# A change to a kernel

A Trainium2 kernel in raw Bass. Each change is traced through the code before it is run; then its result is given, and at the end why.

## The inputs

From the reference program:

~~~python
kernel_name = 'mk_recurrent_d1_jaxref_r8_478c8e'
~~~

The reference program's inputs, by name, type and shape:

~~~text
L0_attn_x: float32 [1, 2048, 128]
L0_attn_Wq: float32 [128, 128]
L0_attn_bq: float32 [128]
L0_attn_Wk: float32 [128, 128]
L0_attn_bk: float32 [128]
L0_attn_Wv: float32 [128, 128]
L0_attn_bv: float32 [128]
L0_attn_Wo: float32 [128, 128]
L0_attn_bo: float32 [128]
L0_attn_rel_emb: float32 [32, 16]
L0_ffn_router_w: float32 [16, 128]
L0_ffn_router_b: float32 [16]
L0_ffn_w1: float32 [16, 256, 128]
L0_ffn_w2: float32 [16, 128, 256]
L0_ffn_w3: float32 [16, 256, 128]
L0_ffn_ln_g: float32 [16, 128]
L0_ffn_ln_b: float32 [16, 128]
~~~

## The kernel

This version passes the check below. Parts that the changes do not touch are left out, as marked.

~~~python
from contextlib import ExitStack
import numpy as np
import concourse.bass as bass
from concourse import mybir
F32 = mybir.dt.float32
BF16 = mybir.dt.bfloat16
I32 = mybir.dt.int32
U32 = mybir.dt.uint32
ALU = mybir.AluOpType
ACT = mybir.ActivationFunctionType
AX = mybir.AxisListType
P = 128
N = 2048
D = 128
H = 16
HD = D // H
T = N // P
QC = 4
CH = QC * P
C = T // QC
GH = 4
G = H // GH
PARTS = 3
PROD = PARTS * PARTS * HD
ROWS = PROD + PARTS
BUCKETS = 32
MAX_DISTANCE = 128
SCALE = HD ** -0.5
SPAN = 3 * P
MASKED = -3.0e38
EPS = 1e-5
VW = 16
COLS = P // GH
SAFE_SUM = 1.0e30
E = 16
FF = 256
TOP = 2
SLOT_TILES = N * TOP // P + E - 1
LOOP_TILES = 48
MADE_TILES = LOOP_TILES + 4
NB = 4
WROW = 2 * FF + FF + 2 * D
def interleaved(c):
    far = [j for j in range(QC * (c + 1)) if j < QC * c - 1]
    near = [j for j in range(QC * (c + 1)) if j >= QC * c - 1]
    order = []
    while far or near:
        order += far[:1] + near[:1]
        far, near = far[1:], near[1:]
    return order
STEPS = [(c, j) for c in range(C) for j in interleaved(c)]
FIRST_STEP = [min(u for u, (c, _) in enumerate(STEPS) if c == k) for k in range(C)]
LAST_STEP = [max(u for u, (c, _) in enumerate(STEPS) if c == k) for k in range(C)]
NS = len(STEPS)
PAIRS = GH // 2
BIASED = [(c, j) for c, j in STEPS if j >= QC * c - 1]
PRIME = 4
ST_BUFS = 3
P_BUFS = 2
# ... lines 60 to 73 left out
    def __init__(self, engine, sem):
        self.engine, self.sem, self.base, self.done = engine, sem, 0, 0
    def did(self, instruction):
        instruction.then_inc(self.sem, 1)
        self.done += 1
    def wait(self):
        self.engine.wait_ge(self.sem, self.base + self.done)
    def round(self, index, size):
        self.start, self.size, self.base, self.done = self.base + self.done, size, self.base + self.done + index * size, 0
    def rounds_end(self, count):
        assert self.done == self.size, (self.done, self.size)
        self.base, self.done = self.start + count * self.size, 0
def build(nc, x, w_t, bqk, rows, rel, router_t, experts, hot, mask, ident, tri, iota, partition, ones, out):
    ctx = ExitStack()
    def sb(name, shape, dt=F32):
        return ctx.enter_context(nc.sbuf_tensor(name, shape, dt))
    def sem(name):
        return ctx.enter_context(nc.semaphore(name))
    parts_dram = nc.dram_tensor("parts_dram", [2, H, PARTS, HD, N], BF16).ap()
    shift_dram = nc.dram_tensor("shift_dram", [2, PARTS, GH * T, P], BF16).ap()
    bias_dram = nc.dram_tensor("bias_dram", [H, SPAN], F32).ap()
    slots_in = nc.dram_tensor("slots_in", [MADE_TILES * P, D], F32).ap()
    slots_out = nc.dram_tensor("slots_out", [LOOP_TILES * P, D], F32).ap()
    with ctx:
# ... lines 98 to 118 left out
        aug = [sb(f"aug{b}", [P, 2, GH, N], BF16) for b in range(2)]
# ... lines 120 to 144 left out
        before = spare[:, 3 * T * E:3 * T * E + (T + 1) * E].rearrange("p (t e) -> p t e", e=E)
        work = sb("work", [P, 10240])
        qkT = work[:, 0:2 * N].rearrange("p (s n) -> p s n", s=2)
        x_sb = work[:, 2 * N:3 * N].rearrange("p (t d) -> p t d", d=D)
        qk_part = work[:, 2 * N:2 * N + PARTS * N].bitcast(BF16).rearrange("p (s a n) -> p s a n", s=2, a=PARTS)
        prob = [work[:, b * GH * CH:(b + 1) * GH * CH].rearrange("p (h n) -> p h n", h=GH) for b in range(P_BUFS)]
        expert_w = [work[:, b * WROW:(b + 1) * WROW] for b in range(NB)]
        slot_x = [work[:, NB * WROW + b * D:NB * WROW + (b + 1) * D] for b in range(NB)]
        at = NB * WROW + NB * D
        slot_xT = [work[:, at + b * P:at + (b + 1) * P] for b in range(NB)]
        at += NB * P
        gate = [work[:, at + b * FF:at + (b + 1) * FF] for b in range(2)]
        at += 2 * FF
        hidden = [work[:, at + b * FF:at + (b + 1) * FF] for b in range(2)]
        at += 2 * FF
        slot_y = [work[:, at + b * D:at + (b + 1) * D] for b in range(NB)]
# ... lines 161 to 168 left out
        tiles_e = sb("tiles_e", [P, E])
        start_e = sb("start_e", [P, E + 1])
        slot_f = sb("slot_f", [P, TOP, T])
        slot_i = sb("slot_i", [P, TOP, T], I32)
        wrow_f = sb("wrow_f", [P, MADE_TILES])
        wrow_i = sb("wrow_i", [P, MADE_TILES], I32)
        wrow_now = sb("wrow_now", [P, NB], I32)
        weight = sb("weight", [P, TOP, T])
        e2 = sb("e2", [P, T])
        e2p1 = sb("e2p1", [P, T])
        y_st6 = sb("y_st6", [P, 6])
        y_mv = sb("y_mv", [P, 2, 2])
        y_rstd = sb("y_rstd", [P, 2])
        y_eps = sb("y_eps", [P, 1])
        y_norm = sb("y_norm", [P, D])
        y_gain = sb("y_gain", [P, D])
        ps = ctx.enter_context(nc.psum_tensor("ps", [P, 8, CH], F32))
        pair_ps = [ps[:, 2 * b:2 * b + 2, :] for b in range(ST_BUFS)]
        out_ps = ps[:, 6, :]
        misc_ps = ps[:, 7, :]
        x_in = [sem(f"x_in{c}") for c in range(C)]
        consts_in = sem("consts_in")
        x_again_in = sem("x_again_in")
        weights_in = sem("weights_in")
        aug_ones_in = sem("aug_ones_in")
        dve_done = sem("dve_done")
        pool_done = sem("pool_done")
        one_row_set = sem("one_row_set")
        stats_ready = sem("stats_ready")
        rstd_ready = sem("rstd_ready")
        xn_ready = sem("xn_ready")
        xT_in_psum = sem("xT_in_psum")
# ... lines 201 to 215 left out
        slots_ready = sem("slots_ready")
# ... lines 217 to 220 left out
        PRE_PROJ = 3 * C
        CONSTS = 7
        WEIGHTS = 4
        def attention_sems(tag):
            names = ("aug_in v_ready shift_ready shift_out shift_in scores_ready biased probs_ready "
                     "pv_done out_copied misc_ready misc_free out_done").split()
            return {n: sem(f"{tag}_{n}") for n in names}
        att = attention_sems("att")
# ... lines 229 to 235 left out
        passed = sem("passed")
        o_transposed = sem("o_transposed")
        oT_ready = sem("oT_ready")
        y_in_psum = sem("y_in_psum")
        attended_ready = sem("attended_ready")
        idx_ready = sem("idx_ready")
        expert_in = [sem(f"expert_in{b}") for b in range(NB)]
        slot_x_in = [sem(f"slot_x_in{b}") for b in range(NB)]
        slot_xT_in_psum = sem("slot_xT_in_psum")
        slot_xT_ready = sem("slot_xT_ready")
        up_in_psum = sem("up_in_psum")
        gate_ready = sem("gate_ready")
        hidden_ready = sem("hidden_ready")
# ... lines 249 to 252 left out
        slot_y_out = [sem(f"slot_y_out{b}") for b in range(NB)]
# ... lines 254 to 258 left out
        MISC_G = T + 1 + C
# ... lines 260 to 264 left out
        def apart(engine):
            engine.sem_inc(passed, 1)
        def pe_window(s, b, tile, uses):
            nc.tensor.wait_ge(s["misc_free"], PRIME + uses)
            for h in range(GH):
                cols = slice(tile * P, (tile + 1) * P)
                last = nc.tensor.matmul(misc_ps[:, h * P:(h + 1) * P], aug[b][0:PROD, 0, h, cols],
                                        aug[b][0:PROD, 1, h, cols], start=True, stop=True)
            last.then_inc(s["misc_ready"], 1)
        def pe_shift(s, uses):
            nc.tensor.wait_ge(s["misc_free"], PRIME + uses)
            nc.tensor.wait_ge(s["shift_ready"], 1 + 2 * s["groups_shifted"])
            apart(nc.tensor)
            nc.tensor.transpose(misc_ps[0:GH * T, 0:P], neg_max[:, :], ident_sb[:, :]).then_inc(s["misc_ready"], 1)
        def pe_out_turn(s, q, c, uses):
            nc.tensor.wait_ge(s["out_copied"], PRIME + q + 1)
            nc.tensor.wait_ge(s["misc_free"], PRIME + uses)
            for t in range(QC):
                last = nc.tensor.transpose(misc_ps[:, t * P:(t + 1) * P], o_sb[c % 2][:, t * P:(t + 1) * P],
                                           ident_sb[:, :])
            last.then_inc(s["misc_ready"], 1)
        def pe_pv(s, g, b, u):
            c, j = STEPS[u]
            first = max(j, QC * c)
            col = (first - QC * c) * P
            n = CH - col
            if u in FIRST_STEP:
                nc.tensor.wait_ge(s["out_copied"], PRIME + g * C + c)
            nc.tensor.wait_ge(s["probs_ready"], PRIME + g * (PAIRS * NS) + PAIRS * (u + 1))
            for h in range(GH):
                last = nc.tensor.matmul(out_ps[h * COLS:h * COLS + VW, col:CH], v_aug[b][:, j, h, :],
                                        prob[u % P_BUFS][:, h, 0:n], start=(u in FIRST_STEP), stop=(u in LAST_STEP),
                                        skip_group_check=True)
            last.then_inc(s["pv_done"], 1)
        def pe_group(s, g, b, prepare):
            misc = s["misc_first"] + g * s["misc_group"]
            used = 0
            s["groups_shifted"] = g + 1
            nc.tensor.wait_ge(s["aug_in"], 16 * AUG_DMAS * (g + 1))
            nc.tensor.wait_ge(s["shift_in"], 16 * (g + 1))
            nc.tensor.wait_ge(s["v_ready"], g + 1)
            for u, (c, j) in enumerate(STEPS):
                first = max(j, QC * c)
                n = (QC * (c + 1) - first) * P
                for pair in range(PAIRS):
                    k = PAIRS * u + pair
                    freed = k - ST_BUFS + 1 if k >= ST_BUFS else [-1, 0, -2][k]
                    nc.tensor.wait_ge(s["probs_ready"], PRIME + g * (PAIRS * NS) + freed)
                    for i in range(2):
                        h = 2 * pair + i
                        nc.tensor.matmul(pair_ps[k % ST_BUFS][:, i, 0:n], aug[b][0:ROWS, 1, h, j * P:(j + 1) * P],
                                         aug[b][0:ROWS, 0, h, first * P:first * P + n],
                                         start=True, stop=True).then_inc(s["scores_ready"], 1)
                if u:
                    pe_pv(s, g, b, u - 1)
                if prepare and u in window_at:
                    tile = window_at[u]
                    if tile == 0:
# ... lines 323 to 333 left out
        def act_group(s, g, b):
            for u, (c, j) in enumerate(STEPS):
                n = (QC * (c + 1) - max(j, QC * c)) * P
                for pair in range(PAIRS):
                    k = PAIRS * u + pair
                    if (c, j) in BIASED:
                        nc.scalar.wait_ge(s["biased"], g * (GH * len(BIASED)) + GH * BIASED.index((c, j)) + 2 * (pair + 1))
                    else:
                        nc.scalar.wait_ge(s["scores_ready"], PRIME + g * (GH * NS) + 2 * (k + 1))
# ... lines 343 to 346 left out
        def dve_window(s, steps, head, tile, uses):
            nc.vector.wait_ge(s["misc_ready"], uses + 1)
            steps.did(nc.vector.tensor_tensor(scored[:, :].rearrange("p (h k) -> p h k", h=GH),
                                              misc_ps[:, :].rearrange("p (h k) -> p h k", h=GH),
                                              bias_pm[:, bass.ds(head, GH), 0:P], ALU.add))
            steps.wait()
            nc.vector.reduce_max(row_max[:, :, tile:tile + 1], scored[:, :].rearrange("p (h k) -> p h k", h=GH),
                                 AX.X).then_inc(s["misc_free"], 1)
# ... lines 355 to 370 left out
        def dve_out_copy(s, g, c):
            nc.vector.wait_ge(s["pv_done"], PRIME + g * NS + LAST_STEP[c] + 1)
            nc.vector.tensor_copy(o_sb[c % 2][:, :], out_ps[:, :]).then_inc(s["out_copied"], 1)
        def dve_out_norm(s, steps, head, c, uses):
            nc.vector.wait_ge(s["misc_ready"], uses + 1)
            view = misc_ps[:, :].rearrange("p (t h v) -> p t h v", t=QC, h=GH)
            tiles = slice(QC * c, QC * c + QC)
            nc.vector.tensor_copy(l_all[:, tiles, bass.ds(head, GH)], view[:, :, :, HD])
            steps.did(nc.vector.reciprocal(l_rcp[:, :, :], view[:, :, :, HD]))
            steps.wait()
            to = o_all[:, tiles, bass.ds(head * HD, GH * HD)].rearrange("p t (h d) -> p t h d", h=GH)
            for t in range(QC):
                last = nc.vector.tensor_tensor(to[:, t], view[:, t, :, 0:HD],
                                               l_rcp[:, t, :].unsqueeze(2).to_broadcast([P, GH, HD]), ALU.mult)
            last.then_inc(s["misc_free"], 1)
# ... lines 386 to 413 left out
        DVE_WINDOW = 1
        DVE_SHIFT = 1 + 2 * (PARTS - 1)
        DVE_GROUP = T * DVE_WINDOW + DVE_SHIFT + C
        def pool_v(s, b, head):
            nc.gpsimd.tensor_copy(v_aug[b][:, :, :, 0:HD],
                                  v_all[:, :, bass.ds(head * HD, GH * HD)].rearrange("p t (h d) -> p t h d", h=GH)
                                  ).then_inc(s["v_ready"], 1)
        def sync_aug(s, b, head):
            first = head * HD * N
            for kp in range(PARTS):
                row = kp * PARTS * HD
                q_rows = bass.AP(parts_dram.tensor, PARTS * first, [[N, PARTS * HD], [PARTS * HD * N, GH], [1, N]])
                nc.sync.dma_start(aug[b][row:row + PARTS * HD, 0, :, :], q_rows).then_inc(s["aug_in"], 16)
                for qp in range(PARTS):
                    k_rows = bass.AP(parts_dram.tensor, PARTS * (P * N + first) + kp * HD * N,
                                     [[N, HD], [PARTS * HD * N, GH], [1, N]])
                    nc.sync.dma_start(aug[b][row + qp * HD:row + (qp + 1) * HD, 1, :, :], k_rows
                                      ).then_inc(s["aug_in"], 16)
        def sync_shift(s, b, done):
            nc.sync.wait_ge(s["shift_ready"], 2 * (done + 1))
            nc.sync.dma_start(shift_dram[b].rearrange("a g n -> g a n"), shift_p[:, :, :]).then_inc(s["shift_out"], 16)
            nc.sync.wait_ge(s["shift_out"], 16 * (done + 1))
            nc.sync.dma_start(aug[b][PROD:ROWS, 0, :, :].rearrange("p h n -> p (h n)"),
                              shift_dram[b].rearrange("a g n -> a (g n)")).then_inc(s["shift_in"], 16)
        AUG_DMAS = PARTS * (1 + PARTS)
        def next_head(n, half):
            return (2 * n + 1) * GH if half == 0 else 2 * GH
        MAX_UNITS = [(t, k) for t in range(T) for k in range(t // QC + 1)]
        def pe_maxima(s, g, b):
            nc.tensor.wait_ge(s["aug_in"], 16 * AUG_DMAS * (g + 1))
            nc.tensor.wait_ge(s["probs_ready"], PRIME + g * (PAIRS * NS))
            for v, (t, k) in enumerate(MAX_UNITS):
                n = (min(QC * (k + 1), t + 1) - QC * k) * P
                nc.tensor.wait_ge(exact_max_free, PRIME + g * len(MAX_UNITS) + v)
                for h in range(GH):
                    last = nc.tensor.matmul(ps[:, h, 0:n], aug[b][0:PROD, 0, h, t * P:(t + 1) * P],
                                            aug[b][0:PROD, 1, h, k * CH:k * CH + n], start=True, stop=True)
                last.then_inc(exact_max_ready, 1)
        def dve_maxima(steps, g, head):
            for v, (t, k) in enumerate(MAX_UNITS):
                tiles = range(QC * k, min(QC * (k + 1), t + 1))
                nc.vector.wait_ge(exact_max_ready, g * len(MAX_UNITS) + v + 1)
                for tile in tiles:
                    if tile >= t - 1:
# ... lines 458 to 463 left out
                if k == t // QC:
                    nc.vector.wait_ge(exact_max_free, PRIME + g * len(MAX_UNITS) + v + 1)
                    steps.did(nc.vector.reduce_max(row_max[:, :, t:t + 1], part_max[:, :, 0:k + 1], AX.X))
            steps.wait()
        DVE_MAXIMA = sum(tile >= t - 1 for t, k in MAX_UNITS for tile in range(QC * k, min(QC * (k + 1), t + 1))) + T
        att["misc_first"], att["misc_group"] = T + 1, MISC_G
        exact["misc_first"], exact["misc_group"] = 1, C + 1
        def redo_needed(engine):
            engine.wait_ge(redo_known, 1)
            return engine.value_load(redo[0:1, 0:1], min_val=0, max_val=1)
        block = ctx.enter_context(nc.Block())
        @block.sync
        def _(sync):
            sync.dma_start(ident_sb[:, :], ident).then_inc(consts_in, 16)
            for c in range(C):
                tokens = x[c * CH:(c + 1) * CH, :].rearrange("(t p) d -> p t d", p=P)
                sync.dma_start(x_sb[:, QC * c:QC * (c + 1), :], tokens).then_inc(x_in[c], 16)
            sync.dma_start(w_sb[:, :, :], w_t).then_inc(weights_in, 16)
            sync.dma_start(bqk_sb[:, :], bqk).then_inc(weights_in, 16)
            sync.dma_start(row_sb[:, :], rows).then_inc(weights_in, 16)
            sync.dma_start(router_sb[:, :], router_t).then_inc(weights_in, 16)
            for b in range(2):
                sync.dma_start(aug[b][PROD:ROWS, 1, :, :].rearrange("p h n -> p (h n)"), ones).then_inc(aug_ones_in, 16)
            sync.wait_ge(zeros_set, 1)
            for s in range(0, MADE_TILES, 2):
                sync.dma_start(slots_in[s * P:(s + 2) * P, :].rearrange("(t p) d -> p t d", p=P),
                               zeros[:, :].rearrange("p (t d) -> p t d", t=2)).then_inc(slots_zeroed, 16)
            sync.wait_ge(bias_rows_ready, 1)
            sync.dma_start(bias_dram, bias_rows).then_inc(bias_rows_out, 16)
# ... lines 493 to 495 left out
            for side in range(2):
                for a in range(PARTS):
                    sync.wait_ge(parts_ready, side * PARTS + a + 1)
                    rows_a = bass.AP(parts_dram.tensor, (side * P * PARTS + a * HD) * N,
                                     [[PARTS * HD * N, H], [N, HD], [1, N]])
                    sync.dma_start(rows_a, qk_part[:, side, a, :]).then_inc(parts_out, 16)
            sync.wait_ge(parts_out, 16 * 2 * PARTS)
            sync_aug(att, 0, 0)
            sync_shift(att, 0, 0)
            sync.wait_ge(slots_ready, 1)
            with sync.Fori(0, G // 2) as n:
                for half in range(2):
                    g = 2 * n + half
                    sync.wait_ge(att["scores_ready"], PRIME + g * (GH * NS))
                    sync_aug(att, 1 - half, next_head(n, half))
                    sync_shift(att, 1 - half, g + 1)
            sync.wait_ge(att["aug_in"], 16 * AUG_DMAS * (G + 1))
            sync.wait_ge(att["shift_in"], 16 * (G + 1))
            with sync.If(redo_needed(sync)):
                with sync.Fori(0, G) as g:
# ... lines 516 to 518 left out
                sync.wait_ge(exact["aug_in"], 16 * AUG_DMAS * G)
                sync.wait_ge(exact["shift_in"], 16 * G)
            sync.wait_ge(slots_filled, 16 * TOP * T)
            sync.wait_ge(attended_ready, C)
            for s in range(NB):
                sync.dma_start(slot_x[s], slots_in[s * P:(s + 1) * P, :]).then_inc(slot_x_in[s], 16)
            with sync.Fori(0, LOOP_TILES // NB) as n:
                for i in range(NB):
                    s = n * NB + i
                    sync.wait_ge(slot_xT_in_psum, s + 1)
                    sync.dma_start(slot_x[i], slots_in[bass.ds((s + NB) * P, P), :]).then_inc(slot_x_in[i], 16)
                    sync.wait_ge(slot_y_ready, PRIME + s + 1)
                    sync.dma_start(slots_out[bass.ds(s * P, P), :], slot_y[i]).then_inc(slot_y_out[i], 16)
            sync.wait_ge(slot_y_ready, PRIME + LOOP_TILES)
            sync.dma_start(x_again, x.rearrange("(t p) d -> p t d", p=P)).then_inc(x_again_in, 16)
            for c in range(C):
                sync.wait_ge(result_ready, c + 1)
                sync.dma_start(out[c * CH:(c + 1) * CH, :].rearrange("(t p) d -> p t d", p=P),
                               mixed[:, QC * c:QC * (c + 1), :]).then_inc(result_out, 16)
            sync.wait_ge(result_out, 16 * C)
        @block.gpsimd
        def _(pool):
            steps = Steps(nc.gpsimd, pool_done)
            nc.gpsimd.memset(zeros[:, :], 0.0).then_inc(zeros_set, 1)
            nc.gpsimd.memset(one_row[:, :], 1.0).then_inc(one_row_set, 1)
            steps.did(nc.gpsimd.memset(neg_half[:, :], -0.5))
            pool.wait_ge(stats_ready, T)
            steps.did(nc.gpsimd.tensor_scalar(var_eps[:, :], mv[:, :, 1], EPS, None, ALU.add))
            steps.wait()
            nc.gpsimd.tensor_tensor(rstd[:, :], var_eps[:, :], neg_half[:, :], ALU.pow).then_inc(rstd_ready, 1)
            nc.gpsimd.memset(v_aug[0][:, :, :, :], 1.0).then_inc(v_ones_set, 1)
            pool.wait_ge(proj_ready, PRE_PROJ)
            nc.gpsimd.memset(v_aug[1][:, :, :, :], 1.0).then_inc(v_ones_set, 1)
            pool.wait_ge(v_ones_set, 2)
            pool_v(att, 0, 0)
            pool.wait_ge(slots_zeroed, 16 * (MADE_TILES // 2))
            pool.wait_ge(slots_ready, 1)
            for t in range(T):
                for k in range(TOP):
                    pool.indirect_dma_start(
                        out=slots_in[:, :], out_offset=bass.IndirectOffsetOnAxis(ap=slot_i[:, k, t:t + 1], axis=0),
                        in_=xn[:, t, :], in_offset=None).then_inc(slots_filled, 16)
            with pool.Fori(0, G // 2) as n:
                for half in range(2):
                    g = 2 * n + half
                    pool.wait_ge(att["pv_done"], PRIME + g * NS)
                    apart(pool)
                    pool_v(att, 1 - half, next_head(n, half))
            pool.wait_ge(att["v_ready"], G + 1)
            with pool.If(redo_needed(pool)):
                with pool.Fori(0, G) as g:
                    pool.wait_ge(exact["pv_done"], PRIME + g * NS)
                    apart(pool)
                    pool_v(exact, 0, g * GH)
                pool.wait_ge(exact["pv_done"], PRIME + G * NS)
            pool.wait_ge(attended_ready, C)
            def fetch(s, b):
                nc.gpsimd.tensor_copy(wrow_now[:, b:b + 1], wrow_i[:, bass.ds(s, 1)]).then_inc(idx_ready, 1)
                pool.wait_ge(idx_ready, s + 1)
                apart(pool)
                pool.indirect_dma_start(
                    out=expert_w[b], out_offset=None, in_=experts[:, :],
                    in_offset=bass.IndirectOffsetOnAxis(ap=wrow_now[:, b:b + 1], axis=0)).then_inc(expert_in[b], 16)
            for s in range(2):
                fetch(s, s)
            with pool.Fori(0, LOOP_TILES // NB) as n:
                for i in range(NB):
                    s = n * NB + i
                    pool.wait_ge(slot_y_ready, PRIME + s - 1)
                    apart(pool)
                    fetch(s + 2, (i + 2) % NB)
                    pool.wait_ge(y_stats_ready, s + 1)
                    apart(pool)
                    nc.gpsimd.tensor_scalar(y_eps[:, :], y_mv[:, i % 2, 1:2], EPS, None, ALU.add).then_inc(y_rstd_ready, 1)
                    pool.wait_ge(y_rstd_ready, 2 * s + 1)
                    apart(pool)
                    nc.gpsimd.tensor_tensor(y_rstd[:, i % 2:i % 2 + 1], y_eps[:, :], neg_half[:, 0:1],
                                            ALU.pow).then_inc(y_rstd_ready, 1)
            for b in range(NB):
                pool.wait_ge(slot_y_out[b], 16 * (LOOP_TILES // NB + 1))
            pool.wait_ge(hidden_ready, PRIME + LOOP_TILES + 1)
            pool.wait_ge(slot_xT_ready, LOOP_TILES + 2)
            for b in range(NB):
                pool.wait_ge(expert_in[b], 16 * len(range(b, LOOP_TILES + 2, NB)))
                pool.wait_ge(slot_x_in[b], 16 * len(range(b, LOOP_TILES + NB, NB)))
            for t in range(T):
                for k in range(TOP):
                    pool.indirect_dma_start(
                        out=chosen[k][:, t, :], out_offset=None, in_=slots_out[:, :],
                        in_offset=bass.IndirectOffsetOnAxis(ap=slot_i[:, k, t:t + 1], axis=0)
                        ).then_inc(chosen_in[t // QC], 16)
        @block.tensor
        def _(pe):
            pe.wait_ge(consts_in, 16 * CONSTS)
            for t in range(T):
                pe.wait_ge(xn_ready, t + 1)
                nc.tensor.transpose(ps[:, t // QC, (t % QC) * P:(t % QC + 1) * P], xn[:, t, :], ident_sb[:, :]
                                    ).then_inc(xT_in_psum, 1)
            nc.tensor.matmul(ps[0:H, 7, 0:SPAN], rel_sb[:, :], hot_sb, start=True, stop=True).then_inc(bias_in_psum, 1)
            pe.wait_ge(weights_in, 16 * WEIGHTS)
            pe.wait_ge(one_row_set, 1)
            for t in range(T):
                pe.wait_ge(xT_ready, t // QC + 1)
                nc.tensor.matmul(ps[:, 6, t * E:(t + 1) * E], xnT[:, t * P:(t + 1) * P], router_sb[:, :],
                                 start=True, stop=False)
                last = nc.tensor.matmul(ps[:, 6, t * E:(t + 1) * E], one_row[:, :], row_sb[:, 2 * D:2 * D + E],
                                        start=False, stop=True)
            last.then_inc(logits_in_psum, 1)
            for i in range(2 * C):
                c = i % C
                if i >= 2:
                    pe.wait_ge(proj_ready, i - 1)
                nc.tensor.matmul(ps[:, 4 + i % 2, :], w_sb[:, i // C, :], xnT[:, c * CH:(c + 1) * CH],
                                 start=True, stop=True).then_inc(proj_in_psum, 1)
# ... lines 633 to 655 left out
            with pe.Fori(0, G // 2) as n:
                for half in range(2):
                    pe_group(att, 2 * n + half, half, True)
            pe.wait_ge(largest_sum_ready, 1)
            nc.tensor.transpose(misc_ps[0:1, 0:P], largest_sum[:, :], ident_sb[:, :]).then_inc(largest_sum_turned, 1)
            with pe.If(redo_needed(pe)):
                with pe.Fori(0, G) as g:
# ... lines 663 to 665 left out
                    pe_group(exact, g, 0, False)
                pe.wait_ge(exact["misc_free"], PRIME + G * exact["misc_group"])
            for t in range(T):
                last = nc.tensor.transpose(ps[:, t // QC, (t % QC) * P:(t % QC + 1) * P], o_all[:, t, :], ident_sb[:, :])
                if t % QC == QC - 1:
                    last.then_inc(o_transposed, 1)
            for c in range(C):
                pe.wait_ge(oT_ready, c + 1)
                for t in range(QC):
                    to = ps[:, 4 + c % 2, t * P:(t + 1) * P]
                    tok = (QC * c + t) * P
                    if c >= 2 and t == 0:
                        pe.wait_ge(attended_ready, c - 1)
                    nc.tensor.matmul(to, oT[:, tok:tok + P], w_sb[:, 3, :], start=True, stop=False)
                    last = nc.tensor.matmul(to, one_row[:, :], row_sb[:, D:2 * D], start=False, stop=True)
                last.then_inc(y_in_psum, 1)
            def turn(s, i):
                pe.wait_ge(slot_x_in[i % NB], 16 * (round_of(s, i) + 1))
                nc.tensor.transpose(ps[:, 2 + i % 2, 0:P], slot_x[i % NB], ident_sb[:, :]).then_inc(slot_xT_in_psum, 1)
            def up(s, i):
                pe.wait_ge(slot_xT_ready, s + 1)
                pe.wait_ge(expert_in[i % NB], 16 * (round_of(s, i) + 1))
                for f in range(2 * FF // P):
                    last = nc.tensor.matmul(ps[:, i % 2, f * P:(f + 1) * P], expert_w[i % NB][:, f * P:(f + 1) * P],
                                            slot_xT[i % NB], start=True, stop=True)
                last.then_inc(up_in_psum, 1)
            def round_of(s, i):
                return (s - i) // NB if type(s) is int else s_round[0] + i // NB
            s_round = [0]
            pe.wait_ge(attended_ready, C)
            turn(0, 0)
            turn(1, 1)
            up(0, 0)
            with pe.Fori(0, LOOP_TILES // NB) as n:
                s_round[0] = n
                for i in range(NB):
                    s = n * NB + i
                    pe.wait_ge(hidden_ready, PRIME + s)
                    up(s + 1, i + 1)
                    pe.wait_ge(slot_xT_ready, s + 1)
                    turn(s + 2, i + 2)
                    pe.wait_ge(hidden_ready, PRIME + s + 1)
                    pe.wait_ge(slot_y_ready, PRIME + s - 1)
                    for f in range(FF // P):
                        last = nc.tensor.matmul(ps[:, 4 + i % 2, 0:D], hidden[i % 2][:, f * P:(f + 1) * P],
                                                expert_w[i][:, 2 * FF + f * D:2 * FF + (f + 1) * D],
                                                start=(f == 0), stop=(f == FF // P - 1))
                    last.then_inc(down_in_psum, 1)
        @block.scalar
        def _(act):
            act.dma_start(rel_sb[:, :], rel).then_inc(consts_in, 16)
            act.dma_start(hot_sb, hot).then_inc(consts_in, 16)
            act.dma_start(mask_sb, mask).then_inc(consts_in, 16)
            act.dma_start(tri_sb[:, :, :], tri).then_inc(consts_in, 16)
            act.dma_start(iota_sb[:, :], iota).then_inc(consts_in, 16)
            act.dma_start(part_sb[:, :], partition).then_inc(consts_in, 16)
            for c in range(C):
                act.wait_ge(xT_in_psum, QC * (c + 1))
                nc.scalar.copy(xnT[:, c * CH:(c + 1) * CH], ps[:, c, :]).then_inc(xT_ready, 1)
                nc.scalar.copy(xnT_keys[:, c * CH:(c + 1) * CH].rearrange("p (t k) -> p t k", t=QC)[:, :, ::-1],
                               ps[:, c, :].rearrange("p (t k) -> p t k", t=QC)).then_inc(xT_keys_ready, 1)
            act.wait_ge(weights_in, 16 * WEIGHTS)
            for i in range(PRE_PROJ):
                c = i % C
                act.wait_ge(proj_in_psum, i + 1)
                if i < 2 * C:
                    to = qkT[:, i // C, c * CH:(c + 1) * CH].rearrange("p (t k) -> p t k", t=QC)
                    if i >= C:
                        to = to[:, :, ::-1]
                    nc.scalar.activation(to, ps[:, 4 + i % 2, :].rearrange("p (t k) -> p t k", t=QC), ACT.Identity,
                                         bias=bqk_sb[:, i // C:i // C + 1]).then_inc(proj_ready, 1)
                else:
                    nc.scalar.copy(v_all[:, QC * c:QC * (c + 1), :].rearrange("p t d -> p (t d)"),
                                   ps[:, 4 + i % 2, :]).then_inc(proj_ready, 1)
            act.wait_ge(top_ready, 1)
            nc.scalar.activation(e2[:, :], e2[:, :], ACT.Exp).then_inc(e2_ready, 1)
            act.wait_ge(parts_out, 16 * 2 * PARTS)
            with act.Fori(0, G // 2) as n:
                for half in range(2):
                    act_group(att, 2 * n + half, half)
            with act.If(redo_needed(act)):
                with act.Fori(0, G) as g:
                    act_group(exact, g, 0)
                act.wait_ge(exact["probs_ready"], PRIME + G * (PAIRS * NS))
            for c in range(C):
                act.wait_ge(o_transposed, c + 1)
                nc.scalar.copy(oT[:, c * CH:(c + 1) * CH], ps[:, c, :]).then_inc(oT_ready, 1)
            def turned(s, i):
                act.wait_ge(slot_xT_in_psum, s + 1)
                nc.scalar.copy(slot_xT[i % NB], ps[:, 2 + i % 2, 0:P]).then_inc(slot_xT_ready, 1)
            def gated(s, i):
                act.wait_ge(up_in_psum, s + 1)
                nc.scalar.activation(gate[i % 2], ps[:, i % 2, 0:FF], ACT.Tanh, scale=0.5).then_inc(gate_ready, 1)
            turned(0, 0)
            turned(1, 1)
            gated(0, 0)
            with act.Fori(0, LOOP_TILES // NB) as n:
                for i in range(NB):
                    s = n * NB + i
                    act.wait_ge(hidden_ready, PRIME + s)
                    gated(s + 1, i + 1)
                    turned(s + 2, i + 2)
            for c in range(C):
                act.wait_ge(mixed_ready, c + 1)
                nc.scalar.activation(tanh_out[:, QC * c:QC * (c + 1), :], mixed[:, QC * c:QC * (c + 1), :],
                                     ACT.Tanh, scale=0.5).then_inc(tanh_ready, 1)
        @block.vector
        def _(dve):
# ... lines 774 to 782 left out
            for t in range(T):
                if t % QC == 0:
                    dve.wait_ge(x_in[t // QC], 16)
                steps.did(nc.vector.bn_stats(st6[:, t, :], x_sb[:, t, :]))
            for t in range(T):
                if t == 0:
                    steps.wait()
                nc.vector.bn_aggr(mv[:, t, :], st6[:, t, :]).then_inc(stats_ready, 1)
            dve.wait_ge(rstd_ready, 1)
            for t in range(T):
                nc.vector.tensor_scalar(xn[:, t, :], x_sb[:, t, :], mv[:, t, 0:1], rstd[:, t:t + 1],
# ... lines 794 to 889 left out
            nc.vector.reduce_max(largest_sum[:, :], l_all[:, :, :].rearrange("p t h -> p (t h)"), AX.X
                                 ).then_inc(largest_sum_ready, 1)
            dve.wait_ge(largest_sum_turned, 1)
            steps.did(nc.vector.reduce_max(largest_row[:, :], misc_ps[0:1, 0:P], AX.X))
            steps.wait()
            nc.vector.tensor_scalar(redo[:, :], largest_row[:, :], SAFE_SUM, None, ALU.is_gt).then_inc(redo_known, 1)
            again = Steps(nc.vector, exact_done)
            with dve.If(redo_needed(dve)):
# ... lines 898 to 902 left out
                again.rounds_end(G)
                dve.wait_ge(exact["misc_free"], PRIME + G * exact["misc_group"])
            dve.wait_ge(slots_filled, 16 * TOP * T)
            for c in range(C):
                dve.wait_ge(y_in_psum, c + 1)
                nc.vector.tensor_copy(attended[:, QC * c:QC * (c + 1), :].rearrange("p t d -> p (t d)"),
                                      ps[:, 4 + c % 2, :]).then_inc(attended_ready, 1)
            def activate(s, i):
                bank = ps[:, i % 2, :]
                dve.wait_ge(gate_ready, s + 1)
                steps.did(nc.vector.scalar_tensor_tensor(out=gate[i % 2], in0=gate[i % 2], scalar=1.0,
                                                         in1=bank[:, 0:FF], op0=ALU.add, op1=ALU.mult))
                steps.wait()
                nc.vector.scalar_tensor_tensor(out=hidden[i % 2], in0=gate[i % 2], scalar=0.5,
                                               in1=bank[:, FF:2 * FF], op0=ALU.mult, op1=ALU.mult
                                               ).then_inc(hidden_ready, 1)
            activate(0, 0)
            with dve.Fori(0, LOOP_TILES // NB) as n:
                steps.round(n, 4 * NB)
                for i in range(NB):
                    s = n * NB + i
                    dve.wait_ge(down_in_psum, s + 1)
                    y = ps[:, 4 + i % 2, 0:D]
                    steps.did(nc.vector.bn_stats(y_st6[:, :], y))
                    steps.wait()
                    apart(dve)
                    nc.vector.bn_aggr(y_mv[:, i % 2, :], y_st6[:, :]).then_inc(y_stats_ready, 1)
                    activate(s + 1, i + 1)
                    dve.wait_ge(y_stats_ready, s + 1)
                    dve.wait_ge(y_rstd_ready, 2 * (s + 1))
                    steps.did(nc.vector.tensor_scalar(y_norm[:, :], y, y_mv[:, i % 2, 0:1], y_rstd[:, i % 2:i % 2 + 1],
                                                      ALU.subtract, ALU.mult))
                    steps.wait()
                    steps.did(nc.vector.tensor_tensor(y_gain[:, :], y_norm[:, :], expert_w[i][:, 3 * FF:3 * FF + D],
                                                      ALU.mult))
                    steps.wait()
                    dve.wait_ge(slot_y_out[i], 16 * (n + 1))
                    nc.vector.tensor_tensor(slot_y[i], y_gain[:, :], expert_w[i][:, 3 * FF + D:WROW],
                                            ALU.add).then_inc(slot_y_ready, 1)
            steps.rounds_end(LOOP_TILES // NB)
            for c in range(C):
                tiles = slice(QC * c, QC * (c + 1))
                dve.wait_ge(chosen_in[c], 16 * TOP * QC)
                for t in range(QC * c, QC * (c + 1)):
                    steps.did(nc.vector.tensor_scalar(chosen[1][:, t, :], chosen[1][:, t, :], weight[:, 1, t:t + 1],
                                                      None, ALU.mult))
                steps.wait()
                for t in range(QC * c, QC * (c + 1)):
                    last = nc.vector.scalar_tensor_tensor(out=mixed[:, t, :], in0=chosen[0][:, t, :],
                                                          scalar=weight[:, 0, t:t + 1], in1=chosen[1][:, t, :],
                                                          op0=ALU.mult, op1=ALU.add)
                last.then_inc(mixed_ready, 1)
                dve.wait_ge(tanh_ready, c + 1)
                steps.did(nc.vector.scalar_tensor_tensor(out=tanh_out[:, tiles, :], in0=tanh_out[:, tiles, :],
                                                         scalar=1.0, in1=mixed[:, tiles, :], op0=ALU.add, op1=ALU.mult))
# ... lines 958 to 961 left out
                steps.wait()
                dve.wait_ge(x_again_in, 16)
                nc.vector.tensor_tensor(mixed[:, tiles, :], tanh_out[:, tiles, :], x_again[:, tiles, :],
                                        ALU.add).then_inc(result_ready, 1)
def kernel(**inputs):
# ... lines 967 to 973 left out
    def each_row(a):
        return np.broadcast_to(a[:, None, :], (E, P, D))
# ... lines 976 to 994 left out
    for name, a in arrays.items():
        given[f"in_{name}"] = np.ascontiguousarray(a)
        args.append(nc.dram_tensor(f"in_{name}", a.shape, mybir.dt.from_np(a.dtype), kind="ExternalInput").ap())
    args.append(nc.dram_tensor("out", (N, D), F32, kind="ExternalOutput").ap())
# ... lines 999 to 1002 left out
~~~

## The check

Each version is built for the chip and then run in the instruction-level simulator with its race detector on. The run must end, and the outputs must be finite and agree with the reference within bounds. A version can fail by a data race, a semaphore race, a deadlock, NaN or inf, wrong values, a read of memory that it has not written, or a refusal by the build. The simulator fills memory that was never written with NaN and refuses most reads of bytes that still belong to an earlier tile. The race detector takes semaphore waits and drains, with what follows from them, as order. Queue order serves between TensorE's matmuls and transposes, except in the row-tile case below; on another engine it does not order a compute instruction's write after an earlier compute instruction's read, whatever the distance. It also counts as data races, when nothing orders them, two engines on one PSUM bank and 32-partition quadrant, reads included; two matmuls from different row tiles of one tiling mode into one bank and quadrant; and two Pool instructions in which different Q7 cores both read or both write the same 16 partitions, the cores being counted from each operand's start partition. A wait on an engine's compute instruction covers its earlier compute instructions. Most reads of SBUF or PSUM bytes last written under another tensor's name are refused, padding included.

## Change 1, to the kernel above

~~~diff
--- before.py
+++ after.py
@@ -37,8 +37,10 @@
 TOP = 2
 SLOT_TILES = N * TOP // P + E - 1
 LOOP_TILES = 48
-MADE_TILES = LOOP_TILES + 4
 NB = 4
+WB = 8
+AHEAD = WB - 2
+MADE_TILES = LOOP_TILES + AHEAD
 WROW = 2 * FF + FF + 2 * D
 def interleaved(c):
     far = [j for j in range(QC * (c + 1)) if j < QC * c - 1]
@@ -148,9 +150,10 @@
         x_sb = work[:, 2 * N:3 * N].rearrange("p (t d) -> p t d", d=D)
         qk_part = work[:, 2 * N:2 * N + PARTS * N].bitcast(BF16).rearrange("p (s a n) -> p s a n", s=2, a=PARTS)
         prob = [work[:, b * GH * CH:(b + 1) * GH * CH].rearrange("p (h n) -> p h n", h=GH) for b in range(P_BUFS)]
-        expert_w = [work[:, b * WROW:(b + 1) * WROW] for b in range(NB)]
-        slot_x = [work[:, NB * WROW + b * D:NB * WROW + (b + 1) * D] for b in range(NB)]
-        at = NB * WROW + NB * D
+        expert_w = [aug[b // NB][:, 0, :, :].rearrange("p h n -> p (h n)").bitcast(F32)[:, b % NB * WROW:(b % NB + 1) * WROW]
+                    for b in range(WB)]
+        slot_x = [work[:, b * D:(b + 1) * D] for b in range(NB)]
+        at = NB * D
         slot_xT = [work[:, at + b * P:at + (b + 1) * P] for b in range(NB)]
         at += NB * P
         gate = [work[:, at + b * FF:at + (b + 1) * FF] for b in range(2)]
@@ -172,7 +175,7 @@
         slot_i = sb("slot_i", [P, TOP, T], I32)
         wrow_f = sb("wrow_f", [P, MADE_TILES])
         wrow_i = sb("wrow_i", [P, MADE_TILES], I32)
-        wrow_now = sb("wrow_now", [P, NB], I32)
+        wrow_now = sb("wrow_now", [P, WB], I32)
         weight = sb("weight", [P, TOP, T])
         e2 = sb("e2", [P, T])
         e2p1 = sb("e2p1", [P, T])
@@ -191,6 +194,7 @@
         x_again_in = sem("x_again_in")
         weights_in = sem("weights_in")
         aug_ones_in = sem("aug_ones_in")
+        padding_set = sem("padding_set")
         dve_done = sem("dve_done")
         pool_done = sem("pool_done")
         one_row_set = sem("one_row_set")
@@ -239,7 +243,7 @@
         y_in_psum = sem("y_in_psum")
         attended_ready = sem("attended_ready")
         idx_ready = sem("idx_ready")
-        expert_in = [sem(f"expert_in{b}") for b in range(NB)]
+        expert_in = [sem(f"expert_in{b}") for b in range(WB)]
         slot_x_in = [sem(f"slot_x_in{b}") for b in range(NB)]
         slot_xT_in_psum = sem("slot_xT_in_psum")
         slot_xT_ready = sem("slot_xT_ready")
@@ -312,8 +316,8 @@
                     nc.tensor.wait_ge(s["probs_ready"], PRIME + g * (PAIRS * NS) + freed)
                     for i in range(2):
                         h = 2 * pair + i
-                        nc.tensor.matmul(pair_ps[k % ST_BUFS][:, i, 0:n], aug[b][0:ROWS, 1, h, j * P:(j + 1) * P],
-                                         aug[b][0:ROWS, 0, h, first * P:first * P + n],
+                        nc.tensor.matmul(pair_ps[k % ST_BUFS][:, i, 0:n], aug[b][:, 1, h, j * P:(j + 1) * P],
+                                         aug[b][:, 0, h, first * P:first * P + n],
                                          start=True, stop=True).then_inc(s["scores_ready"], 1)
                 if u:
                     pe_pv(s, g, b, u - 1)
@@ -471,6 +475,8 @@
         def redo_needed(engine):
             engine.wait_ge(redo_known, 1)
             return engine.value_load(redo[0:1, 0:1], min_val=0, max_val=1)
+        def padding(b, side):
+            return aug[b][P // 2:P, side, :, :].rearrange("p h n -> p (h n)").bitcast(F32)
         block = ctx.enter_context(nc.Block())
         @block.sync
         def _(sync):
@@ -482,8 +488,6 @@
             sync.dma_start(bqk_sb[:, :], bqk).then_inc(weights_in, 16)
             sync.dma_start(row_sb[:, :], rows).then_inc(weights_in, 16)
             sync.dma_start(router_sb[:, :], router_t).then_inc(weights_in, 16)
-            for b in range(2):
-                sync.dma_start(aug[b][PROD:ROWS, 1, :, :].rearrange("p h n -> p (h n)"), ones).then_inc(aug_ones_in, 16)
             sync.wait_ge(zeros_set, 1)
             for s in range(0, MADE_TILES, 2):
                 sync.dma_start(slots_in[s * P:(s + 2) * P, :].rearrange("(t p) d -> p t d", p=P),
@@ -499,10 +503,13 @@
                     rows_a = bass.AP(parts_dram.tensor, (side * P * PARTS + a * HD) * N,
                                      [[PARTS * HD * N, H], [N, HD], [1, N]])
                     sync.dma_start(rows_a, qk_part[:, side, a, :]).then_inc(parts_out, 16)
+            sync.wait_ge(padding_set, 3)
+            for b in range(2):
+                sync.dma_start(aug[b][PROD:ROWS, 1, :, :].rearrange("p h n -> p (h n)"), ones).then_inc(aug_ones_in, 16)
             sync.wait_ge(parts_out, 16 * 2 * PARTS)
             sync_aug(att, 0, 0)
             sync_shift(att, 0, 0)
-            sync.wait_ge(slots_ready, 1)
+            sync.wait_ge(padding_set, 4)
             with sync.Fori(0, G // 2) as n:
                 for half in range(2):
                     g = 2 * n + half
@@ -522,13 +529,14 @@
             sync.wait_ge(attended_ready, C)
             for s in range(NB):
                 sync.dma_start(slot_x[s], slots_in[s * P:(s + 1) * P, :]).then_inc(slot_x_in[s], 16)
-            with sync.Fori(0, LOOP_TILES // NB) as n:
-                for i in range(NB):
-                    s = n * NB + i
+            with sync.Fori(0, LOOP_TILES // WB) as n:
+                for i in range(WB):
+                    s = n * WB + i
+                    b = i % NB
                     sync.wait_ge(slot_xT_in_psum, s + 1)
-                    sync.dma_start(slot_x[i], slots_in[bass.ds((s + NB) * P, P), :]).then_inc(slot_x_in[i], 16)
+                    sync.dma_start(slot_x[b], slots_in[bass.ds((s + NB) * P, P), :]).then_inc(slot_x_in[b], 16)
                     sync.wait_ge(slot_y_ready, PRIME + s + 1)
-                    sync.dma_start(slots_out[bass.ds(s * P, P), :], slot_y[i]).then_inc(slot_y_out[i], 16)
+                    sync.dma_start(slots_out[bass.ds(s * P, P), :], slot_y[b]).then_inc(slot_y_out[b], 16)
             sync.wait_ge(slot_y_ready, PRIME + LOOP_TILES)
             sync.dma_start(x_again, x.rearrange("(t p) d -> p t d", p=P)).then_inc(x_again_in, 16)
             for c in range(C):
@@ -546,6 +554,10 @@
             steps.did(nc.gpsimd.tensor_scalar(var_eps[:, :], mv[:, :, 1], EPS, None, ALU.add))
             steps.wait()
             nc.gpsimd.tensor_tensor(rstd[:, :], var_eps[:, :], neg_half[:, :], ALU.pow).then_inc(rstd_ready, 1)
+            pool.wait_ge(rstd_ready, 1)
+            for b, side in ((0, 0), (0, 1), (1, 1)):
+                nc.gpsimd.memset(padding(b, side), 0.0).then_inc(padding_set, 1)
+            pool.wait_ge(padding_set, 3)
             nc.gpsimd.memset(v_aug[0][:, :, :, :], 1.0).then_inc(v_ones_set, 1)
             pool.wait_ge(proj_ready, PRE_PROJ)
             nc.gpsimd.memset(v_aug[1][:, :, :, :], 1.0).then_inc(v_ones_set, 1)
@@ -553,6 +565,9 @@
             pool_v(att, 0, 0)
             pool.wait_ge(slots_zeroed, 16 * (MADE_TILES // 2))
             pool.wait_ge(slots_ready, 1)
+            pool.wait_ge(att["v_ready"], 1)
+            nc.gpsimd.memset(padding(1, 0), 0.0).then_inc(padding_set, 1)
+            pool.wait_ge(padding_set, 4)
             for t in range(T):
                 for k in range(TOP):
                     pool.indirect_dma_start(
@@ -572,6 +587,7 @@
                     pool_v(exact, 0, g * GH)
                 pool.wait_ge(exact["pv_done"], PRIME + G * NS)
             pool.wait_ge(attended_ready, C)
+            pool.wait_ge(att["shift_in"], 16 * (G + 1))
             def fetch(s, b):
                 nc.gpsimd.tensor_copy(wrow_now[:, b:b + 1], wrow_i[:, bass.ds(s, 1)]).then_inc(idx_ready, 1)
                 pool.wait_ge(idx_ready, s + 1)
@@ -579,14 +595,14 @@
                 pool.indirect_dma_start(
                     out=expert_w[b], out_offset=None, in_=experts[:, :],
                     in_offset=bass.IndirectOffsetOnAxis(ap=wrow_now[:, b:b + 1], axis=0)).then_inc(expert_in[b], 16)
-            for s in range(2):
+            for s in range(AHEAD):
                 fetch(s, s)
-            with pool.Fori(0, LOOP_TILES // NB) as n:
-                for i in range(NB):
-                    s = n * NB + i
+            with pool.Fori(0, LOOP_TILES // WB) as n:
+                for i in range(WB):
+                    s = n * WB + i
                     pool.wait_ge(slot_y_ready, PRIME + s - 1)
                     apart(pool)
-                    fetch(s + 2, (i + 2) % NB)
+                    fetch(s + AHEAD, (i + AHEAD) % WB)
                     pool.wait_ge(y_stats_ready, s + 1)
                     apart(pool)
                     nc.gpsimd.tensor_scalar(y_eps[:, :], y_mv[:, i % 2, 1:2], EPS, None, ALU.add).then_inc(y_rstd_ready, 1)
@@ -598,8 +614,9 @@
                 pool.wait_ge(slot_y_out[b], 16 * (LOOP_TILES // NB + 1))
             pool.wait_ge(hidden_ready, PRIME + LOOP_TILES + 1)
             pool.wait_ge(slot_xT_ready, LOOP_TILES + 2)
+            for b in range(WB):
+                pool.wait_ge(expert_in[b], 16 * len(range(b, LOOP_TILES + AHEAD, WB)))
             for b in range(NB):
-                pool.wait_ge(expert_in[b], 16 * len(range(b, LOOP_TILES + 2, NB)))
                 pool.wait_ge(slot_x_in[b], 16 * len(range(b, LOOP_TILES + NB, NB)))
             for t in range(T):
                 for k in range(TOP):
@@ -684,22 +701,22 @@
                 nc.tensor.transpose(ps[:, 2 + i % 2, 0:P], slot_x[i % NB], ident_sb[:, :]).then_inc(slot_xT_in_psum, 1)
             def up(s, i):
                 pe.wait_ge(slot_xT_ready, s + 1)
-                pe.wait_ge(expert_in[i % NB], 16 * (round_of(s, i) + 1))
+                pe.wait_ge(expert_in[i % WB], 16 * (round_of(s, i, WB) + 1))
                 for f in range(2 * FF // P):
-                    last = nc.tensor.matmul(ps[:, i % 2, f * P:(f + 1) * P], expert_w[i % NB][:, f * P:(f + 1) * P],
+                    last = nc.tensor.matmul(ps[:, i % 2, f * P:(f + 1) * P], expert_w[i % WB][:, f * P:(f + 1) * P],
                                             slot_xT[i % NB], start=True, stop=True)
                 last.then_inc(up_in_psum, 1)
-            def round_of(s, i):
-                return (s - i) // NB if type(s) is int else s_round[0] + i // NB
+            def round_of(s, i, buffers=NB):
+                return s // buffers if type(s) is int else s_round[0] * (WB // buffers) + i // buffers
             s_round = [0]
             pe.wait_ge(attended_ready, C)
             turn(0, 0)
             turn(1, 1)
             up(0, 0)
-            with pe.Fori(0, LOOP_TILES // NB) as n:
+            with pe.Fori(0, LOOP_TILES // WB) as n:
                 s_round[0] = n
-                for i in range(NB):
-                    s = n * NB + i
+                for i in range(WB):
+                    s = n * WB + i
                     pe.wait_ge(hidden_ready, PRIME + s)
                     up(s + 1, i + 1)
                     pe.wait_ge(slot_xT_ready, s + 1)
@@ -759,9 +776,9 @@
             turned(0, 0)
             turned(1, 1)
             gated(0, 0)
-            with act.Fori(0, LOOP_TILES // NB) as n:
-                for i in range(NB):
-                    s = n * NB + i
+            with act.Fori(0, LOOP_TILES // WB) as n:
+                for i in range(WB):
+                    s = n * WB + i
                     act.wait_ge(hidden_ready, PRIME + s)
                     gated(s + 1, i + 1)
                     turned(s + 2, i + 2)
@@ -917,10 +934,10 @@
                                                in1=bank[:, FF:2 * FF], op0=ALU.mult, op1=ALU.mult
                                                ).then_inc(hidden_ready, 1)
             activate(0, 0)
-            with dve.Fori(0, LOOP_TILES // NB) as n:
-                steps.round(n, 4 * NB)
-                for i in range(NB):
-                    s = n * NB + i
+            with dve.Fori(0, LOOP_TILES // WB) as n:
+                steps.round(n, 4 * WB)
+                for i in range(WB):
+                    s = n * WB + i
                     dve.wait_ge(down_in_psum, s + 1)
                     y = ps[:, 4 + i % 2, 0:D]
                     steps.did(nc.vector.bn_stats(y_st6[:, :], y))
@@ -936,10 +953,10 @@
                     steps.did(nc.vector.tensor_tensor(y_gain[:, :], y_norm[:, :], expert_w[i][:, 3 * FF:3 * FF + D],
                                                       ALU.mult))
                     steps.wait()
-                    dve.wait_ge(slot_y_out[i], 16 * (n + 1))
-                    nc.vector.tensor_tensor(slot_y[i], y_gain[:, :], expert_w[i][:, 3 * FF + D:WROW],
+                    dve.wait_ge(slot_y_out[i % NB], 16 * (n * (WB // NB) + i // NB + 1))
+                    nc.vector.tensor_tensor(slot_y[i % NB], y_gain[:, :], expert_w[i][:, 3 * FF + D:WROW],
                                             ALU.add).then_inc(slot_y_ready, 1)
-            steps.rounds_end(LOOP_TILES // NB)
+            steps.rounds_end(LOOP_TILES // WB)
             for c in range(C):
                 tiles = slice(QC * c, QC * (c + 1))
                 dve.wait_ge(chosen_in[c], 16 * TOP * QC)
~~~

### Trace

1. Hunks in order.
- Constants: `WB = 8`, `AHEAD = 6`, `MADE_TILES` 52 → 54.
- `expert_w` moves from `work` to eight views of `aug[0]` and `aug[1]` side 0; `slot_x` onward starts at `work` column 0.
- `wrow_now` gets 8 columns; `padding_set` is new; `expert_in` has 8 semaphores.
- `pe_group` score matmuls contract over all 128 partitions instead of 75.
- `padding(b, side)` is new; the ones DMAs come later; sync waits on `padding_set` at 3 and 4.
- Pool memsets the padding and waits on `att["shift_in"]` before `fetch`.
- The expert loops on all five engines run 6 rounds of 8; `round_of`, the final waits and `steps.round` follow.

2. Geometry. `aug[b]` is [128, 2, 4, 2048] bf16, so side 0 is 8192 bf16, or 4096 fp32 after the bitcast. `WROW` = 512+256+256 = 1024. Slice `b % NB * WROW` ends at 4096 for b%4 = 3, an exact fit that stays in side 0. Reads and writes both go under the `aug` name. In `work`: slot_x 0–512, slot_xT –1024, gate –1536, hidden –2048, slot_y –2560, inside the old 0–6656 extent.

3. Are partitions 75–127 written before the matmuls read them? `padding` covers partitions 64–127 of all 4096 fp32 columns of one side. Four memsets cover (0,0), (0,1), (1,1), (1,0). Zero fp32 is zero bf16. Rows 64–74 are rewritten by DMA. `sync.wait_ge(padding_set, 3)` precedes both ones DMAs, `sync_aug(att, 0, 0)` and `sync_shift(att, 0, 0)`. `sync.wait_ge(padding_set, 4)` precedes the loop that first fills `aug[1]`. PE waits on `aug_in` and `shift_in` from those DMAs, so the memsets precede its reads by way of sync. The ones rows rest on an `aug_ones_in` wait in left-out lines.

4. Do the memsets hit something aliased? The late (1,0) memset follows `pool.wait_ge(slots_ready, 1)`, the same guard sync used before refilling `aug[1]`. Side 1 of both buffers received ones very early in the old code, at partitions 72–74 over every column, so no 128-partition tensor was live there. For (0,0) the aliases, if any, are in left-out lines; nothing printed uses those bytes before `sync_aug`. This remains unseen.

5. Pool core rule. A memset starting at partition 64 puts core 0 on 64–79, while a full-height instruction puts core 4 there. Before the first three: `pool.wait_ge(rstd_ready, 1)` covers every earlier Pool instruction. After them: `pool.wait_ge(padding_set, 3)` before the `v_aug[0]` memset. Before the fourth: `pool.wait_ge(att["v_ready"], 1)`; after it: the wait on 4. The three among themselves share start and extent, so cores match. The Trainium skill's GPSIMD page says that consecutive Pool instructions are no barrier between cores, and these waits meet that.

6. Can start-up deadlock? Pool reaches `padding_set` 3 after `rstd`, which needs only x and DVE statistics. Value 4 needs `slots_zeroed` (27 DMAs, 432 = 16·27, issued by sync earlier), `slots_ready` from DVE (already awaited by sync at this spot), and `v_ready` 1 after `PRE_PROJ`. The ones DMAs now follow the `parts_ready` waits; a consumer of `aug_ones_in` that ran before the q/k projections would hang, but the printed PE code up to those projections has no such wait. Lines 633–655 are left out.

7. First fetch against old users of `aug`. Pool waits on `attended_ready` ≥ 4: DVE copies after PE's `y_in_psum`, which follows every `pe_group` matmul, the exact ones included. Is the extra group G = 4, sent to `aug[0]` by `sync_aug(att, 0, ...)` at g = 3, complete? `shift_in` ≥ 80 covers the shift DMA but not by itself the `aug_in` DMAs, since the shift load's 3 rows run on fewer SDMA engines than the 24-row and 8-row `aug_in` DMAs. However `sync_shift` first waits on `shift_ready`, which DVE raises from maxima over `pe_window` matmuls, and those read both sides of rows 0–71 of the new group. The `aug_in` wait for those matmuls is in the left-out part of `pe_group`; with it, the chain reaches the pool wait. Exact-path DMAs are awaited by `pe_group(exact, ...)` itself.

8. Weight ring by hand. Prologue: tiles 0–5 in buffers 0–5. s = 0: fetch 6 into buffer 6, wait `PRIME - 1` = 3. s = 2: fetch 8 into buffer 0, wait PRIME+1, so tile 0's `slot_y` is done, after its down matmul and both DVE reads of `expert_w[0]`. s = 23 (n=2, i=7): fetch 29 into 13%8 = 5, whose last user is tile 21; PRIME+22 covers it. s = 47: fetch 53 into buffer 5, last user 45, covered. `wrow_now` column b has the same cover, since the earlier DMA ended before `up`. `wrow_i` has 54 columns; index 53 is the last. Its filling is in left-out lines.

9. PE counts. `up(s + 1, i + 1)` at i = 7: buffer 0, round n + 1, value 16(n+2), tile 8(n+1). `turn(s + 2, i + 2)` at i = 7: slot_x[1], round 2n + 2, tile 8n+9, whose round is 2n+2. Prologue `s // buffers` is 0 throughout. Parity i%2 equals s%2 because 8 is even, so PSUM banks alternate as before.

10. Sync and DVE. slot_x prefetch reaches tile 51 of 54. `slot_y_out[i % NB]` wait: s = 0 gives 16, s = 4 gives 32, n=5, i=7 gives 16·12; matching old n + 1 per four tiles. Steps per tile: bn_stats, activate, norm, gain = 4, so 32 per round, 192 at the end, the old total.

11. Final Pool waits: `range(b, 54, 8)` gives 7 for b = 0–5 and 6 for b = 6, 7, matching fetches 0–53. slot_x: 13 each, matching 4+48 DMAs. `slot_y_out` asks for 13·16, counting the primed one.

12. Moved `work` buffers. slot_x at 0–512 overlays `prob[0]`; sync waits on `attended_ready`, after every PV read. ACT's slot_xT and gate, and DVE's hidden, follow PE signals later than that. For the tail, Pool's waits cover slot_x, slot_xT, hidden and slot_y before `chosen` is gathered. `x_again` waits only on `slot_y_ready`, which does not cover the last slot_y DMAs; its address is in left-out lines, so an overlap with 2048–2560 cannot be shown.

13. Row tiles: contraction over 75 or 128 rows takes the full array height, as does 72 in `pe_window`; nothing changes there.

14. Weighing. Every printed count agrees and each new write has a wait. The riskiest new access is the first `fetch` into `aug[0]`, closed by `pool.wait_ge(att["shift_in"], 16 * (G + 1))` with `attended_ready`. Remaining doubt is a race from unseen aliases of `aug[0]` side 0 or `x_again`. The forecast is a pass.

Verdict before the run: it passes the check (chance of passing: 80 in 100).

### Result

The version passed the check.

## Why change 1 passed

A near version failed with a data race:

~~~text
RaceCondition: Serialization hazard (Pool instruction with Q7 core 4 writing SBUF partitions 64-79 then Pool instruction with Q7 core 0 writing SBUF partitions 64-79): the earlier instruction is Pool instruction #10 and engine Pool is only synchronized with Pool instructions through #9 when the current instruction issues; two Q7 cores both reading, or both writing, the same 16 SBUF partitions at the same time can corrupt data and hang the Pool engine (seen on trn2 hardware). Make the Pool engine wait for the earlier instruction's completion before it issues the current one.
Earlier instruction:
[cut]
~~~

From that version to this one:

~~~diff
--- before.py
+++ after.py
@@ -555,6 +555,8 @@
             steps.wait()
             nc.gpsimd.tensor_tensor(rstd[:, :], var_eps[:, :], neg_half[:, :], ALU.pow).then_inc(rstd_ready, 1)
+            pool.wait_ge(rstd_ready, 1)
             for b, side in ((0, 0), (0, 1), (1, 1)):
                 nc.gpsimd.memset(padding(b, side), 0.0).then_inc(padding_set, 1)
+            pool.wait_ge(padding_set, 3)
             nc.gpsimd.memset(v_aug[0][:, :, :, :], 1.0).then_inc(v_ones_set, 1)
             pool.wait_ge(proj_ready, PRE_PROJ)
@@ -564,5 +566,7 @@
             pool.wait_ge(slots_zeroed, 16 * (MADE_TILES // 2))
             pool.wait_ge(slots_ready, 1)
+            pool.wait_ge(att["v_ready"], 1)
             nc.gpsimd.memset(padding(1, 0), 0.0).then_inc(padding_set, 1)
+            pool.wait_ge(padding_set, 4)
             for t in range(T):
                 for k in range(TOP):
~~~

The deciding rule is printed in the check and repeated by the message: two Pool instructions may not let different Q7 cores both read or both write the same 16 partitions unordered, cores being counted from the operand's start partition. `padding(b, side)` starts at `P // 2`, so core 0 writes partitions 64-79. Full-height Pool writes (`rstd`, `v_aug`) start at 0, so core 4 writes them. The GPSIMD page adds that consecutive Pool instructions are no barrier between cores.

The near version lacked four waits. Its message has core 4 write 64-79, then core 0, with Pool synchronised through #9 and not #10. The likely pair is the `rstd` `tensor_tensor`, which follows a `steps.wait()`, and the first padding memset; the message does not name them. `pool.wait_ge(rstd_ready, 1)` now orders that pair. `pool.wait_ge(padding_set, 3)` orders the memsets before the `v_aug[0]` memset, `pool.wait_ge(att["v_ready"], 1)` orders `pool_v` before the fourth memset, and `pool.wait_ge(padding_set, 4)` orders it before later Pool work. Removing each of those three alone was not run.

The weight ring also holds: at s = 23 tile 29 enters buffer 5 after `PRIME + 22` shows tile 21 finished.

The trace in hindsight. The forecast was right. Step 5 decided it, finding the core shift at partition 64 and naming all four waits, though step 14 ranked the first `fetch` as the riskier access. The counts recompute: 432 for `slots_zeroed`, 192 DVE steps, 7 or 6 fetches per buffer, 13 slot_x loads, 80 for `shift_in`. Steps 3, 4, 6, 7, 8 and 12 leaned on left-out lines; step 4's inference about what else was live in side 1 was a guess. In the simulator the pass settles the doubts over aliases of `aug[0]`, the `aug_ones_in` order and `x_again` against the last slot_y DMAs; it says nothing of them on a chip.

To carry over. When a change adds a Pool compute instruction whose operand starts at a partition other than 0, check that a completion wait or an explicit drain separates it from the Pool instructions on both sides that write the same partitions where it writes, or read the same partitions where it reads, from another start.
